# A change to a kernel

A Trainium2 kernel in raw Bass. Each change is traced through the code before it is run; then its result is given, and at the end why.

## The inputs

From the reference program:

~~~python
kernel_name = 'mk_prb_d1_jaxref_r2_45f734'
_drawn_inputs = setup_inputs
def setup_inputs(seed: int=0):
    np.random.seed(seed)
    _w = jnp.asarray
    def _L0_attn_setup():
        import jax, jax.numpy as jnp
        import numpy as np
        NUM_HEADS = 16
        WINDOW = 64
        def _rel_pos_bias(rel_bias, window):
            coords = jnp.arange(window)
            rel = coords[:, None] - coords[None, :] + (window - 1)
            bias = rel_bias[rel]
            return jnp.transpose(bias, (2, 0, 1))
        key = jax.random.key(seed)
        ks = jax.random.split(key, 5)
        B, S, D = (8, 2048, 512)
        x = jax.random.normal(ks[0], (B, S, D), dtype=jnp.float32)
        qkv_w = jax.random.normal(ks[1], (D, 3 * D), dtype=jnp.float32) * (1.0 / np.sqrt(D))
        qkv_b = jnp.zeros((3 * D,), dtype=jnp.float32)
        proj_w = jax.random.normal(ks[2], (D, D), dtype=jnp.float32) * (1.0 / np.sqrt(D))
        proj_b = jnp.zeros((D,), dtype=jnp.float32)
        rel_bias = jax.random.normal(ks[3], (2 * WINDOW - 1, NUM_HEADS), dtype=jnp.float32) * 0.02
        return {'x': x, 'qkv_w': qkv_w, 'qkv_b': qkv_b, 'proj_w': proj_w, 'proj_b': proj_b, 'rel_bias': rel_bias}
    _L0_attn_in = _L0_attn_setup()
    def _L0_ffn_setup():
        import jax, jax.numpy as jnp
        import numpy as np
        B, T, C, H, E = (4, 1024, 512, 1024, 8)
        CAPACITY_FACTOR = 1.0
        key = jax.random.key(seed)
        ks = jax.random.split(key, 5)
        scale = 0.02
        return {'x': jax.random.normal(ks[0], (B, T, C), dtype=jnp.float32), 'Wg': jax.random.normal(ks[1], (E, C), dtype=jnp.float32) * scale, 'W1': jax.random.normal(ks[2], (E, H, C), dtype=jnp.float32) * scale, 'W2': jax.random.normal(ks[3], (E, C, H), dtype=jnp.float32) * scale, 'W3': jax.random.normal(ks[4], (E, H, C), dtype=jnp.float32) * scale}
    _L0_ffn_in = _L0_ffn_setup()
    _d = {'L0_attn_x': _L0_attn_in['x'], 'L0_attn_qkv_w': _L0_attn_in['qkv_w'], 'L0_attn_qkv_b': _L0_attn_in['qkv_b'], 'L0_attn_proj_w': _L0_attn_in['proj_w'], 'L0_attn_proj_b': _L0_attn_in['proj_b'], 'L0_attn_rel_bias': _L0_attn_in['rel_bias'], 'L0_ffn_Wg': _L0_ffn_in['Wg'], 'L0_ffn_W1': _L0_ffn_in['W1'], 'L0_ffn_W2': _L0_ffn_in['W2'], 'L0_ffn_W3': _L0_ffn_in['W3']}
    _x0 = _d['L0_attn_x']
    _d['L0_attn_x'] = jax.random.normal(jax.random.fold_in(jax.random.key(seed), 1), (2, 4096, 512), dtype=_x0.dtype)
    del _x0
    return _d
def setup_inputs(seed=0):
    import zlib
    import numpy as np
    out = dict(_drawn_inputs(seed))
    spreads = {'L0_attn_qkv_b': (0.0, 0.1), 'L0_attn_proj_b': (0.0, 0.1)}
    factors = {'L0_attn_rel_bias': 27.386,
     'L0_ffn_Wg': 8.0,
     'L0_ffn_W1': 8.0,
     'L0_ffn_W2': 8.0,
     'L0_ffn_W3': 8.0}
    for name, (base, spread) in spreads.items():
        noise = np.random.default_rng([zlib.crc32(name.encode()), seed]).standard_normal(out[name].shape)
        drawn = base * np.exp(spread * noise) if base else spread * noise
        out[name] = jnp.asarray(drawn.astype(out[name].dtype))
    for name, factor in factors.items():
        out[name] = (out[name] * factor).astype(out[name].dtype)
    return out
~~~

## The kernel

This version passes the check below. Parts that the changes do not touch are left out, as marked.

~~~python
from contextlib import ExitStack
import concourse.bass as bass
from concourse import mybir
from concourse.alu_op_type import AluOpType as ALU
ACT = mybir.ActivationFunctionType
AX = mybir.AxisListType
F32 = mybir.dt.float32
F32R = mybir.dt.float32r
BF16 = mybir.dt.bfloat16
I32 = mybir.dt.int32
U32 = mybir.dt.uint32
P = 128
N = 8192
C = 512
KC = C // P
T = 512
NCH = N // T
TT = T // P
W = 64
HD = 32
H = C // HD
G = 4
E = 8
F = 1024
FM = F // P
CAP = N // E
NT = N // P
NS = CAP // P
GATE_COLS = 32
HG = 8
GROUPS = NT // HG
SCALE = HD ** -0.5
# ... lines 33 to 37 left out
class Lists:
    def __init__(self, nc, ctx):
        def sb(name, shape, dt=F32):
            return ctx.enter_context(nc.sbuf_tensor(name, shape, dt))
# ... lines 42 to 52 left out
        self.x_in, self.x_res, self.xn = (sb(n, [P, TT, C]) for n in ("x_in", "x_res", "xn"))
# ... lines 54 to 63 left out
def places_one_hot(nc, dve, k, e):
    v = nc.vector
    if not isinstance(e, int) or e >= 1:
        dve.wait_ge(k.hot_mm, GROUPS * e)
# ... lines 68 to 77 left out
def slots_one_hot(nc, dve, k, e, g):
    if not isinstance(e, int) or e >= 1 or g >= 2:
        dve.wait_ge(k.hot_mm, GROUPS * e + g - 1)
    nc.vector.tensor_tensor(k.hot_b[:, g % 2, :, :],
                            k.slot_b[:, bass.ds(e, 1), HG * g:HG * (g + 1)].rearrange("p o t -> p (o t)").unsqueeze(2).to_broadcast([P, HG, P]),
                            k.iota_b[:, :].unsqueeze(1).to_broadcast([P, HG, P]), ALU.is_equal).then_inc(k.hot_ready, 1)
def compact(nc, pe, k, bank, e, g):
    if g == 0:
        pe.wait_ge(k.values_ready, e + 1)
    pe.wait_ge(k.hot_ready, GROUPS * e + g + 1)
# ... lines 88 to 92 left out
def take_sums(nc, dve, k, bank, e):
    dve.wait_ge(k.hot_mm, GROUPS * (e + 1))
    nc.vector.tensor_copy(k.got[:, :, :].rearrange("p v a -> p (v a)"), bank[:, 0:5 * NS]).then_inc(k.got_ready, 1)
def expert_list(nc, dve, k, e, par, scattered=None):
# ... lines 97 to 100 left out
    v.scalar_tensor_tensor(k.idx_f[:, :], k.got[:, 1, :], float(P), k.got[:, 0, :], ALU.mult, ALU.add).then_inc(k.list_step, 1)
    v.tensor_tensor(k.got[:, 2, :], k.got[:, 2, :], k.got[:, 3, :], ALU.add).then_inc(k.list_step, 1)
    dve.wait_ge(k.list_step, STEPS * e + 3)
    v.tensor_copy(k.idx[par][:, :], k.idx_f[:, :]).then_inc(k.idx_ready, 1)
    v.tensor_tensor(k.weight[par][:, :], k.got[:, 2, :], k.got[:, 4, :], ALU.add).then_inc(k.list_step, 1)
def gather(nc, pool, k, xn_rows, par, tile0):
    pool.nop(nofuse=True)
    for t in range(TT):
        nc.gpsimd.indirect_dma_start(
            out=k.x_in[:, t, :], out_offset=None, in_=xn_rows,
            in_offset=bass.IndirectOffsetOnAxis(ap=k.idx[par][:, tile0 + t:tile0 + t + 1], axis=0)).then_inc(k.xg_in, 16)
def attention_block(nc, d, lists):
    ctx = ExitStack()
    with ctx:
        def sb(name, shape, dt=F32):
            return ctx.enter_context(nc.sbuf_tensor(name, shape, dt))
        def sem(name):
            return ctx.enter_context(nc.semaphore(name))
        wqk_hi, wqk_lo = sb("wqk_hi", [P, 2 * G, KC, P], F32R), sb("wqk_lo", [P, 2 * G, KC, P], F32R)
        wv_hi, wv_lo = sb("wv_hi", [P, KC, C], F32R), sb("wv_lo", [P, KC, C], F32R)
        wp_hi, wp_lo = sb("wp_hi", [P, KC, C], F32R), sb("wp_lo", [P, KC, C], F32R)
        wg = sb("wg", [P, KC, GATE_COLS])
        rel = sb("rel", [P, H, W])
        qk_bias, v_bias, p_bias = sb("qk_bias", [P, 2 * G]), sb("v_bias", [P, C]), sb("p_bias", [P, C])
        ident, x_in, x_res, xn = lists.ident, lists.x_in, lists.x_res, lists.xn
        stats, mv = sb("stats", [P, TT, 6]), sb("mv", [P, TT, 2])
        veps, rstd, power = sb("veps", [P, TT]), sb("rstd", [P, TT]), sb("power", [P, TT])
# ... lines 128 to 138 stand in the diff
        gate_s, above, ties, upto, exps = (sb(n, [P, T]) for n in ("gate_s", "above", "ties", "upto", "exps"))
        pos = ties
        hits = sb("hits", [P, 3, T], BF16)
        ones_row = sb("ones_row", [P, T])
        same, earlier = sb("same", [P, P]), sb("earlier", [P, P])
        top, top_e, top_row, one = sb("top", [P, 1]), sb("top_e", [1, E]), sb("top_row", [1, P]), sb("one", [1, 1])
        pattern, cand, flip, thr = (sb(n, [P, 3], I32) for n in ("pattern", "cand", "flip", "thr"))
        key, kept_i, kept, reach = sb("key", [P, 1], I32), sb("kept_i", [P, 1], I32), sb("kept", [P, 1]), sb("reach", [P, 3])
        cnt, room, esum = sb("cnt", [P, 3]), sb("room", [P, 2]), sb("esum", [P, 1])
        pos_i = hits[:, 0:2, :].bitcast(I32).rearrange("p a b -> p (a b)")
        part_i = sb("part_i", [P, T], I32)
        RAW = [x_res[:, 0:2, :].rearrange("p a b -> p (a b)"), x_res[:, 2:4, :].rearrange("p a b -> p (a b)"),
               pn_sb[:, :, :, :].rearrange("p t h k -> p (t h k)")]
        ps = ctx.enter_context(nc.psum_tensor("ps", [P, 8, 512], F32))
        QB, KB, SP, OT = 0, 1, 2, 4
        V_BANK, P_BANK, X_BANK, G_BANK = (5, 6, 7, 5), (6, 7, 5, 6), (7, 5, 6, QB), 5
        LAST_BANK = (6, 7, 6, 7)
# ... lines 156 to 161 stand in the diff
        consts = sem("consts")
        x_loaded, xn_ready, xn_stored = sem("x_loaded"), sem("xn_ready"), sem("xn_stored")
        stat_ready, mv_ready, veps_ready, rstd_ready = sem("stat_ready"), sem("mv_ready"), sem("veps_ready"), sem("rstd_ready")
        xt_mm, xt_hi_ready, xt_ready = sem("xt_mm"), sem("xt_hi_ready"), sem("xt_ready")
        gate_mm, gate_sb_ready, gate_stored, scores_in = sem("gate_mm"), sem("gate_sb_ready"), sem("gate_stored"), sem("scores_in")
        top_rows, top_t_mm, top_row_ready, top_mm, top_ready = (sem(n) for n in (
            "top_rows", "top_t_mm", "top_row_ready", "top_mm", "top_ready"))
        exps_ready, select_step, part_counts, count_mm, gt_eq_ready, room_mm = (sem(n) for n in (
            "exps_ready", "select_step", "part_counts", "count_mm", "gt_eq_ready", "room_mm"))
        chosen_ready, base_mm, total_part, total_mm, pos_ready, wgt_ready, pos_t_mm, wgt_t_mm = (sem(n) for n in (
            "chosen_ready", "base_mm", "total_part", "total_mm", "pos_ready", "wgt_ready", "pos_t_mm", "wgt_t_mm"))
        wgt_copied, wgt_part_ready, wgt_rest_ready = sem("wgt_copied"), sem("wgt_part_ready"), sem("wgt_rest_ready")
        q_mm, k_mm, q_ready = sem("q_mm"), sem("k_mm"), sem("q_ready")
        ka_ready, kb_ready = sem("ka_ready"), sem("kb_ready")
        v_mm, v_ready = sem("v_mm"), sem("v_ready")
        s_mm, s_ready, max_ready, sub_ready = sem("s_mm"), sem("s_ready"), sem("max_ready"), sem("sub_ready")
        exp_ready, sum_ready, rec_ready, norm_ready = sem("exp_ready"), sem("sum_ready"), sem("rec_ready"), sem("norm_ready")
        pt_mm, pta_ready, ptb_ready = sem("pt_mm"), sem("pta_ready"), sem("ptb_ready")
# ... lines 180 to 182 left out
        def raw_units():
# ... lines 184 to 188 left out
            for (hi, lo), src, u in order:
                c0 = slice(1024 * u, 1024 * (u + 1))
                yield src[:, c0], hi[:, c0], lo[:, c0]
# ... lines 192 to 195 left out
        def _(sp):
# ... lines 197 to 199 left out
            for u, (src, _, _) in enumerate(units):
                if u == 2:
                    for dst, const in ((rel[:, :, :], d["rel"]), (qk_bias[:, :], d["qkb"]),
                                       (v_bias[:, :], d["vb"]), (p_bias[:, :], d["pb"]),
# ... lines 204 to 207 left out
                sp.dma_start(RAW[u % 3], src).then_inc(raw_in[u % 3], 16)
# ... lines 209 to 242 left out
            sp.wait_ge(gate_stored, 64 * NCH)
            for j, term in enumerate((gate_s, above, ties, upto)):
                sp.dma_start(term[:, :], d["gate"][j]).then_inc(scores_in, 16)
            store_out(NCH - 2)
            load_res(NCH - 1)
            sp.wait_ge(xn_stored, 16 * NCH)
            sp.wait_ge(xt_mm, KC * NCH)
            for u in range(2):
                sp.dma_start(lists.raw[u], d["w13"][0, u]).then_inc(lists.w_in[u], 16)
            store_out(NCH - 1)
        @block.gpsimd
        def _(pool):
# ... lines 255 to 260 stand in the diff
            for j in range(3):
                nc.gpsimd.memset(pattern[:, j:j + 1], j + 1).then_inc(consts, 1)
            wide = dict(allow_small_or_imprecise_dtypes=True)
            nc.gpsimd.iota(lists.iota_b[:, :], [[1, P]], 0, 0, **wide).then_inc(consts, 1)
# ... lines 265 to 271 stand in the diff
                pool.wait_ge(veps_ready, c + 1)
                nc.gpsimd.tensor_tensor(rstd[:, :], veps[:, :], power[:, :], ALU.pow).then_inc(rstd_ready, 1)
            def residual(c):
                pool.wait_ge(res_loaded, 16 * (c + 1))
                nc.gpsimd.tensor_tensor(x_res[:, :, :], x_res[:, :, :],
                                        p_bias[:, :].unsqueeze(1).to_broadcast([P, TT, C]), ALU.add).then_inc(res_ready, 1)
            def softmax(s):
                pool.wait_ge(max_ready, s + 1)
                nc.gpsimd.tensor_tensor(s_sb[:, :, :, :], s_sb[:, :, :, :],
                                        s_max[:, :].rearrange("p (t h) -> p t h", t=TT).unsqueeze(3)
                                        .to_broadcast([P, TT, 4, W]), ALU.subtract).then_inc(sub_ready, 1)
                pool.wait_ge(rec_ready, s + 1)
                if not isinstance(s, int) or s >= 1:
                    pool.wait_ge(pt_mm, 2 * s)
                nc.gpsimd.tensor_tensor(pn_sb[:, :, :, :], p_sb[:, :, :, :],
                                        s_rec[:, :].rearrange("p (t h) -> p t h", t=TT).unsqueeze(3)
                                        .to_broadcast([P, TT, 4, W]), ALU.mult).then_inc(norm_ready, 1)
            def chunk(c, first=False, last=False):
                if not first:
                    softmax(G * c - 1)
                if not last:
                    layernorm_rstd(c + 1)
                softmax(G * c)
                if not first:
                    pool.wait_ge(const_in, 96)
# ... lines 297 to 303 stand in the diff
            with pool.Fori(1, NCH - 1) as c:
                chunk(c)
            chunk(NCH - 1, last=True)
            softmax(G * NCH - 1)
            residual(NCH - 1)
            for j in range(2):
                pool.wait_ge(wgt_part_ready, j + 1)
                nc.gpsimd.tensor_tensor(lists.wgt[:, :, :], lists.wgt[:, :, :], lists.wgt_parts[:, :, :, j], ALU.subtract).then_inc(wgt_rest_ready, 1)
            pool.wait_ge(xn_ready, TT * NCH)
            pool.wait_ge(lists.idx_ready, 1)
            gather(nc, pool, lists, d["xn_rows"], 0, 0)
        @block.scalar
        def _(act):
            def split_hi(u):
                act.wait_ge(raw_in[u % 3], 16 * (u // 3 + 1))
                nc.scalar.activation(units[u][1], RAW[u % 3], ACT.Copy).then_inc(raw_hi, 1)
            def xt_hi_part(c):
                for k in range(KC):
                    act.wait_ge(xt_mm, KC * c + k + 1)
                    nc.scalar.activation(xt_hi[:, k, :], ps[:, X_BANK[k], :], ACT.Copy).then_inc(xt_hi_ready, 1)
            def step(s, g, c, scores, qk, pv, next_x, both=False):
                if qk:
                    act.wait_ge(q_mm, s + 1)
                    if scores:
# ... lines 328 to 342 stand in the diff
                if qk:
                    act.wait_ge(k_mm, s + 1)
                    for h in range(4 if both else 2):
                        r = slice(HD * h, HD * (h + 1))
                        i = nc.scalar.activation(k_diag[r, :, h, :], ps[r, KB, :].rearrange("p (w k) -> p w k", k=W),
                                                 ACT.Identity, bias=qk_bias[r, G + g:G + g + 1])
                        if h == 1:
                            i.then_inc(ka_ready, 1)
                        if h == 3:
                            i.then_inc(kb_ready, 1)
                if next_x:
                    xt_hi_part(c + 1)
                if pv:
                    act.wait_ge(o_mm, s - 1)
                    m = (g + 2) % G
                    if m == 0 and not (isinstance(s, int) and s < 6):
                        act.wait_ge(p_mm, TT * (c if g == 2 else c + 1))
                    nc.scalar.activation(ot_hi[:, m, :], ps[:, OT, :], ACT.Copy).then_inc(o_hi_ready, 1)
            def chunk(c, first=False):
                for g in range(G):
                    s = G * c + g
                    step(s, g, c, scores=not (first and g == 0), qk=True, pv=not (first and g < 2), next_x=(g == 3))
            split_hi(0)
            split_hi(1)
            xt_hi_part(0)
# ... lines 368 to 374 stand in the diff
            for g in range(G):
                step(G * (NCH - 1) + g, g, NCH - 1, scores=True, qk=True, pv=True, next_x=False, both=True)
                if g == 2:
                    act.wait_ge(top_ready, 1)
                    nc.scalar.activation(exps[:, :], gate_s[:, :], ACT.Exp, bias=top[:, 0:1]).then_inc(exps_ready, 1)
            step(G * NCH, 0, NCH, scores=True, qk=False, pv=True, next_x=False, both=True)
            step(G * NCH + 1, 1, NCH, scores=False, qk=False, pv=True, next_x=False, both=True)
            act.wait_ge(wgt_t_mm, 1)
            for e in range(E):
                i = nc.scalar.activation(lists.wgt[:, e, :].rearrange("p (c j) -> p c j", j=TT),
                                         ps[:, WGT_T, :].rearrange("p (j c e) -> p e c j", j=TT, e=E)[:, e], ACT.Copy)
            i.then_inc(wgt_copied, 1)
            act.wait_ge(wgt_copied, 1)
            for j in range(3):
                if j >= 1:
                    act.wait_ge(wgt_rest_ready, j)
                nc.scalar.activation(lists.wgt_parts[:, :, :, j], lists.wgt[:, :, :], ACT.Copy).then_inc(wgt_part_ready, 1)
        @block.tensor
        def _(pe):
            def xt(c):
                pe.wait_ge(xn_ready, TT * (c + 1))
                for k in range(KC):
                    if isinstance(c, int) and c == 1 and k == 0:
                        pe.wait_ge(v_ready, TT)
# ... lines 399 to 413 left out
            def scores(s):
# ... lines 415 to 417 left out
                if not isinstance(s, int) or s >= 2:
                    pe.wait_ge(pta_ready, s - 1)
                    pe.wait_ge(ptb_ready, s - 1)
                for t in range(TT):
                    for j in range(4):
                        w = 2 * t + j // 2
                        i = nc.tensor.matmul(ps[32 * j:32 * (j + 1), SP + t // 2, 256 * (t % 2):256 * (t % 2 + 1)],
# ... lines 425 to 443 left out
            def project_v(c, t, last=False):
                bank = (LAST_BANK if last else V_BANK)[t]
                if t == 0:
                    pe.wait_ge(gate_sb_ready, c + 1)
                if last and t >= 2:
                    pe.wait_ge(v_ready, TT * c + t - 1)
                elif t == 3:
                    pe.wait_ge(v_ready, TT * c + 1)
# ... lines 452 to 455 left out
            def probs_t(s):
                pe.wait_ge(norm_ready, s + 1)
                if isinstance(s, int) and s == G * NCH - 1:
                    pe.wait_ge(pta_ready, s)
                    pe.wait_ge(ptb_ready, s)
                else:
                    pe.wait_ge(s_ready, 2 * s + 4)
                for t in range(TT):
                    for hp in range(2):
                        i = nc.tensor.transpose(ps[:, SP + t // 2, 256 * (t % 2) + P * hp:256 * (t % 2) + P * (hp + 1)],
                                                pn_sb[:, t, 2 * hp:2 * hp + 2, :].rearrange("p h k -> p (h k)"), ident[:, :])
                    if t % 2:
                        i.then_inc(pt_mm, 1)
            def pv(s, m):
                pe.wait_ge(pta_ready, s + 1)
# ... lines 471 to 485 stand in the diff
                if t == 0:
                    pe.wait_ge(o_ready, G * (c + 1))
                    if isinstance(c, int) and c == NCH - 1:
                        pe.wait_ge(out_ready, TT * c)
                    else:
                        pe.wait_ge(v_ready, TT * (c + 2))
                elif last and t >= 2:
                    pe.wait_ge(out_ready, TT * c + t - 1)
                elif t == 3:
                    pe.wait_ge(out_ready, TT * c + 1)
                for k in range(KC):
                    i = split3(nc, ps[:, bank, :], ot_hi[:, k, P * t:P * (t + 1)], ot_lo[:, k, P * t:P * (t + 1)],
                               wp_hi[:, k, :], wp_lo[:, k, :], k == 0, k == KC - 1)
                i.then_inc(p_mm, 1)
            def chunk(c, first=False):
                s = G * c
                if not first:
                    scores(s - 1)
                if first:
# ... lines 505 to 509 left out
                if not first:
                    probs_t(s - 2)
                project_k(s, 0)
                if not first:
# ... lines 514 to 521 left out
                if not first:
# ... lines 523 to 525 left out
                if not first:
# ... lines 527 to 533 left out
                if not first:
# ... lines 535 to 539 left out
                pe.wait_ge(v_ready, TT * (c + 1))
                pv(s, 0)
                if not first:
# ... lines 543 to 554 left out
            def last_chunk():
# ... lines 556 to 586 left out
                pe.wait_ge(v_ready, TT * (c + 1))
# ... lines 588 to 608 left out
                    i = nc.tensor.transpose(ps[:, POS_T, P * t:P * (t + 1)], pos[:, P * t:P * (t + 1)], ident[:, :])
                i.then_inc(pos_t_mm, 1)
                probs_t(s + 3)
                pe.wait_ge(total_part, 1)
                pe.wait_ge(out_ready, TT * c)
                row_matmul(ps[:, TOTAL, 0:1], same[:, :], esum[:, :]).then_inc(total_mm, 1)
                pv(s + 3, 3)
                pe.wait_ge(wgt_ready, 1)
                for t in range(TT):
                    i = nc.tensor.transpose(ps[:, WGT_T, P * t:P * (t + 1)], exps[:, P * t:P * (t + 1)], ident[:, :])
                i.then_inc(wgt_t_mm, 1)
                for t in range(TT):
                    project_out(c, t, last=True)
# ... lines 622 to 628 stand in the diff
                chunk(c)
            last_chunk()
        @block.vector
        def _(dve):
            def split_lo(u):
                _, hi, lo = units[u]
                dve.wait_ge(raw_hi, u + 1)
                nc.vector.tensor_tensor(lo, RAW[u % 3], hi.bitcast(F32), ALU.subtract).then_inc(raw_lo, 1)
            def layernorm_stats(c):
                if isinstance(c, int) and c == 0:
                    dve.wait_ge(x_first_in, 16)
                else:
# ... lines 641 to 647 left out
                dve.nop(nofuse=True)
# ... lines 649 to 652 left out
                nc.vector.tensor_scalar(veps[:, :], mv[:, :, 1], EPS, None, ALU.add).then_inc(veps_ready, 1)
# ... lines 654 to 671 left out
            def scale_and_bias(s, m):
                for b in range(2):
# ... lines 674 to 676 left out
                    nc.vector.scalar_tensor_tensor(
                        s_sb[:, 2 * b:2 * b + 2, :, :].rearrange("p t h k -> p t (h k)"),
                        ps[:, SP + b, :].rearrange("p (t n) -> p t n", t=2), SCALE,
                        rel[:, 4 * m:4 * m + 4, :].rearrange("p h k -> p (h k)").unsqueeze(1).to_broadcast([P, 2, 4 * W]),
                        ALU.mult, ALU.add).then_inc(s_ready, 1)
                dve.wait_ge(s_ready, 2 * s + 2)
                nc.vector.tensor_reduce(s_max[:, :], s_sb[:, :, :, :].rearrange("p t h k -> p (t h) k"), AX.X, ALU.max).then_inc(max_ready, 1)
            def normaliser(s):
                dve.wait_ge(exp_ready, s + 1)
                nc.vector.tensor_reduce(s_sum[:, :], p_sb[:, :, :, :].rearrange("p t h k -> p (t h) k"), AX.X, ALU.add).then_inc(sum_ready, 1)
                dve.wait_ge(sum_ready, s + 1)
                if not isinstance(s, int) or s >= 1:
                    dve.wait_ge(norm_ready, s)
                nc.vector.reciprocal(s_rec[:, :], s_sum[:, :]).then_inc(rec_ready, 1)
            def finish_rows(c, t, last=False):
                if t == 0:
                    dve.wait_ge(res_ready, c + 1)
                dve.wait_ge(p_mm, TT * c + t + 1)
                nc.vector.tensor_tensor(x_res[:, t, :], ps[:, (LAST_BANK if last else P_BANK)[t], :], x_res[:, t, :],
                                        ALU.add).then_inc(out_ready, 1)
            def probs_t_part(s):
# ... lines 698 to 704 stand in the diff
                    r = slice(HD * h, HD * (h + 1))
                    i = nc.vector.tensor_scalar(k_diag[r, :, h, :], ps[r, KB, :].rearrange("p (w k) -> p w k", k=W),
                                                qk_bias[r, G + g:G + g + 1], None, ALU.add)
                i.then_inc(kb_ready, 1)
            def v_part(c, t, last=False):
# ... lines 710 to 724 stand in the diff
            def chunk(c, first=False):
                s = G * c
                if not first:
                    scale_and_bias(s - 1, 3)
                    probs_t_part(s - 2)
                    normaliser(s - 1)
                k_part(s, 0)
                if first:
                    v_part(c, 0)
                    v_part(c, 1)
                else:
                    o_lo_part(s - 2, 2)
# ... lines 737 to 739 left out
                if not first:
# ... lines 741 to 744 left out
                if not first:
                    o_lo_part(s - 1, 3)
                for t in range(2 if first else 0, TT):
                    v_part(c, t)
                scale_and_bias(s + 1, 1)
                if not first:
# ... lines 751 to 756 left out
                if not first:
# ... lines 758 to 773 left out
            def take_bits(i):
                dve.wait_ge(count_mm, i + 1)
                then(v.tensor_scalar(reach[:, :], ps[:, SEARCH, 0:3], float(CAP), 0.0, ALU.is_ge, ALU.add, accum_out=kept[:, :]))
                then(v.tensor_copy(kept_i[:, :], kept[:, :]))
                then(v.scalar_tensor_tensor(key[:, :], kept_i[:, :], 30 - 2 * i, key[:, :], ALU.logical_shift_left, ALU.bitwise_or))
            def search(i):
# ... lines 780 to 784 left out
                for j in range(3):
                    n = v.tensor_scalar(hits[:, j, :], gate_s[:, :], thr[:, j:j + 1].bitcast(F32), 0.0, ALU.is_ge, ALU.add,
                                        accum_out=cnt[:, j:j + 1])
                n.then_inc(part_counts, 1)
            def last_chunk():
# ... lines 790 to 796 left out
                then(v.tensor_tensor(gate_s[:, :], gate_s[:, :], above[:, :], ALU.add))
                then(v.tensor_tensor(ties[:, :], ties[:, :], upto[:, :], ALU.add))
                then(v.tensor_tensor(gate_s[:, :], gate_s[:, :], ties[:, :], ALU.add))
# ... lines 800 to 831 left out
                v.tensor_scalar(above[:, :], gate_s[:, :], bound, 0.0, ALU.is_gt, ALU.add, accum_out=cnt[:, 0:1]).then_inc(gt_eq_ready, 1)
                v.tensor_scalar(ties[:, :], gate_s[:, :], bound, 0.0, ALU.is_equal, ALU.add, accum_out=cnt[:, 1:2]).then_inc(gt_eq_ready, 1)
# ... lines 834 to 836 left out
                then(v.tensor_tensor_scan(upto[:, :], ones_row[:, :], ties[:, :], 0.0, ALU.mult, ALU.add))
                dve.wait_ge(room_mm, 2)
                then(v.tensor_scalar(room[:, 0:1], ps[:, SEARCH, 0:1], -1.0, float(CAP), ALU.mult, ALU.add))
                then(v.tensor_tensor(room[:, 1:2], room[:, 0:1], ps[:, SEARCH, 1:2], ALU.subtract))
                then(v.scalar_tensor_tensor(ties[:, :], upto[:, :], room[:, 1:2], ties[:, :], ALU.is_le, ALU.mult))
                v.scalar_tensor_tensor(above[:, :], above[:, :], 1.0, ties[:, :], ALU.mult, ALU.add,
# ... lines 843 to 845 left out
                then(v.tensor_tensor_scan(upto[:, :], ones_row[:, :], above[:, :], 0.0, ALU.mult, ALU.add))
                dve.wait_ge(base_mm, 1)
                then(v.tensor_scalar(room[:, 0:1], ps[:, SEARCH, 2:3], -1.0 - N, None, ALU.add))
                then(v.scalar_tensor_tensor(upto[:, :], upto[:, :], room[:, 0:1], above[:, :], ALU.add, ALU.mult))
                v.tensor_scalar(pos[:, :], upto[:, :], float(N), None, ALU.add).then_inc(pos_ready, 1)
# ... lines 851 to 872 left out
                dve.wait_ge(xt_mm, KC * NCH)
                slots_one_hot(nc, dve, lists, 0, 0)
                o_lo_part(s + 3, 3)
                slots_one_hot(nc, dve, lists, 0, 1)
                places_one_hot(nc, dve, lists, 0)
                dve.wait_ge(wgt_part_ready, 3)
                weights_one_hot(nc, dve, lists, 0)
                for g in range(2, GROUPS):
                    slots_one_hot(nc, dve, lists, 0, g)
                take_sums(nc, dve, lists, ps[:, SEARCH, :], 0)
                expert_list(nc, dve, lists, 0, 0)
                finish_rows(c, 0, last=True)
# ... lines 885 to 890 stand in the diff
            layernorm_apply(0)
            split_lo(0)
            split_lo(1)
            xt_lo_part(0)
            for u in range(2, V_SPLIT):
                split_lo(u)
            gate_rows(0)
# ... lines 898 to 904 stand in the diff
            last_chunk()
def expert_block(nc, d, lists):
    ctx = ExitStack()
    with ctx:
        def sb(name, shape, dt=F32):
            return ctx.enter_context(nc.sbuf_tensor(name, shape, dt))
        def sem(name):
            return ctx.enter_context(nc.semaphore(name))
        HALVES = 2
        w13_hi, w13_lo = sb("w13_hi", [P, FM, 2, KC, P], F32R), sb("w13_lo", [P, FM, 2, KC, P], F32R)
        w2_hi, w2_lo = sb("w2_hi", [P, FM, C], F32R), sb("w2_lo", [P, FM, C], F32R)
        h_hi, h_lo = sb("h_hi", [P, FM, T], F32R), sb("h_lo", [P, FM, T], F32R)
# ... lines 917 to 920 left out
        ps = ctx.enter_context(nc.psum_tensor("ps_e", [P, 8, 512], F32))
# ... lines 922 to 928 left out
        UNITS = FM + FM // 2
        def unit_views(u):
            if u < FM:
                return [w[:, u, :, :, :].rearrange("p a b c -> p (a b c)") for w in (w13_hi, w13_lo)]
            v = 2 * (u - FM)
            return [w[:, v:v + 2, :].rearrange("p a b -> p (a b)") for w in (w2_hi, w2_lo)]
        AHEAD = UNITS - FM
        def first_splits(e):
            return [(e, u) for u in range(AHEAD, UNITS)]
        @block.sync
        def _(sp):
            def load_unit(e, u):
# ... lines 941 to 943 left out
                src = d["w13"][e, u] if u < FM else d["w2"][e, u - FM]
                sp.dma_start(raw[u % 2], src).then_inc(w_in[u % 2], 16)
# ... lines 946 to 951 left out
        def _(pool):
            def gather_half(q, par, tile0, e_idx):
                pool.wait_ge(lists.idx_ready, e_idx)
                pool.wait_ge(xgt_mm, KC * q)
                gather(nc, pool, lists, d["xn"], par, tile0)
            def scatter(q, par, tile0):
                for t in range(TT):
# ... lines 959 to 961 left out
                    pool.nop(nofuse=True)
                    nc.gpsimd.indirect_dma_start(
                        out=d["out"], out_offset=bass.IndirectOffsetOnAxis(ap=lists.idx[par][:, tile0 + t:tile0 + t + 1], axis=0),
                        in_=y[:, t, :], in_offset=None, compute_op=ALU.add).then_inc(scattered, 16)
            pool.wait_ge(lists.out_stored, 16 * NCH)
            def expert(e, par, first=False, last=False):
                q = HALVES * e
                gather_half(q + 1, par, TT, e + 1)
                if not first:
                    scatter(q - 1, 1 - par, TT)
                if not last:
                    gather_half(q + 2, 1 - par, 0, e + 2)
                scatter(q, par, 0)
            expert(0, 0, first=True)
# ... lines 976 to 984 left out
        def _(act):
            def split_hi(e, u):
                n = UNITS * e + u
                act.wait_ge(w_in[u % 2], 16 * (UNITS // 2 * e + u // 2 + 1))
                if not isinstance(e, int) or e >= 1:
                    if u < FM:
                        act.wait_ge(up3_mm, FM * (HALVES * e - 1) + u + 1)
                    else:
                        act.wait_ge(y_mm, TT * HALVES * e)
                nc.scalar.activation(unit_views(u)[0], raw[u % 2], ACT.Copy).then_inc(w_hi_ready, 1)
            def xgt_hi_part(q):
                for k in range(KC):
                    act.wait_ge(xgt_mm, KC * q + k + 1)
                    nc.scalar.activation(xgt_hi[:, k, :], ps[:, k, :], ACT.Copy).then_inc(xgt_hi_ready, 1)
            def half(e, q, hf, par, splits, last=False):
                for m in range(FM):
                    n = FM * q + m
                    act.wait_ge(up1_mm, n + 1)
                    if not isinstance(n, int) or n >= 2:
                        act.wait_ge(hm_ready, n - 1)
                    nc.scalar.activation(silu[:, m % 2, :], ps[:, 2 * (m % 2), :], ACT.Silu).then_inc(silu_ready, 1)
                    act.wait_ge(hm_ready, n + 1)
                    if not isinstance(q, int) or q >= 1:
                        if m < FM - 1:
                            act.wait_ge(down_mm, (FM - 1) * (q - 1) + m + 1)
                        else:
                            act.wait_ge(y_mm, TT * q)
                    nc.scalar.activation(h_hi[:, m, :], hm[:, m % 2, :], ACT.Copy).then_inc(h_hi_ready, 1)
                    if m < len(splits):
                        split_hi(*splits[m])
                if not last:
                    xgt_hi_part(q + 1)
                for t in range(TT):
                    act.wait_ge(y_mm, TT * q + t + 1)
                    if t == 0 and isinstance(q, int) and q == 0:
                        act.wait_ge(lists.out_stored, 16 * NCH)
                    elif t == 0:
                        act.wait_ge(scattered, 16 * TT * q)
                    s = TT * hf + t
                    nc.scalar.activation(y[:, t, :], ps[:, DOWN + t, :], ACT.Copy, scale=weight[par][:, s:s + 1]).then_inc(y_ready, 1)
            def expert(e, par, first=False, last=False):
                q = HALVES * e
                half(e, q, 0, par, first_splits(0) if first else [(e, FM + i) for i in range(FM // 2)])
                half(e, q + 1, 1, par, [] if last else [(e + 1, i) for i in range(FM)], last=last)
# ... lines 1029 to 1032 left out
            expert(0, 0, first=True)
# ... lines 1034 to 1040 left out
        def _(pe):
            def xgt(q):
                pe.wait_ge(lists.xg_in, 16 * TT * (q + 1))
                for k in range(KC):
                    if k % 2 == 0 and (not isinstance(q, int) or q >= 1):
                        pe.wait_ge(hm_ready, FM * q - 1 + k // 2)
# ... lines 1047 to 1049 left out
            def up(q, e, first_half, next_list=False):
                pe.wait_ge(xgt_ready, KC * (q + 1))
                for m in range(FM):
                    if first_half:
                        pe.wait_ge(w_ready, UNITS * e + m + 1)
                    if m >= 2:
                        pe.wait_ge(hm_ready, FM * q + m - 1)
# ... lines 1057 to 1065 left out
            def down(q, e, first_half, next_list=False, tiles=(range(TT),)):
# ... lines 1067 to 1070 left out
                for some in tiles:
                    for k in range(FM):
                        pe.wait_ge(h_ready, FM * q + k + 1)
                        if first_half and k % 2 == 0:
                            pe.wait_ge(w_ready, UNITS * e + FM + k // 2 + 1)
                        for t in some:
                            sl = slice(P * t, P * (t + 1))
                            i = split3(nc, ps[:, DOWN + t, :], h_hi[:, k, sl], h_lo[:, k, sl], w2_hi[:, k, :], w2_lo[:, k, :],
                                       k == 0, k == FM - 1)
                            if k == FM - 1:
                                i.then_inc(y_mm, 1)
                        if k < FM - 1:
# ... lines 1083 to 1093 left out
            expert(0)
            with pe.Fori(1, E - 1) as e:
                expert(e)
            expert(E - 1, last=True)
        @block.vector
        def _(dve):
            v = nc.vector
            def split_lo(e, u):
                n = UNITS * e + u
                dve.wait_ge(w_hi_ready, n + 1)
                hi, lo = unit_views(u)
                v.tensor_tensor(lo, raw[u % 2], hi.bitcast(F32), ALU.subtract).then_inc(w_ready, 1)
            def xgt_lo_part(q):
# ... lines 1107 to 1113 stand in the diff
                    v.tensor_tensor(h_lo[:, m, :], hm[:, m % 2, :], h_hi[:, m, :].bitcast(F32), ALU.subtract).then_inc(h_ready, 1)
# ... lines 1115 to 1123 stand in the diff
                    dve.wait_ge(silu_ready, n + 1)
                    dve.wait_ge(up3_mm, n + 1)
                    v.tensor_tensor(hm[:, m % 2, :], ps[:, 2 * (m % 2) + 1, :], silu[:, m % 2, :], ALU.mult).then_inc(hm_ready, 1)
                    lo(m)
                    if m < len(splits):
# ... lines 1129 to 1135 stand in the diff
                if second_next:
                    places_one_hot(nc, dve, lists, e + 2)
                    weights_one_hot(nc, dve, lists, e + 2)
                half(q + 1, [] if last else [(e + 1, i) for i in range(FM)])
                if not last:
                    xgt_lo_part(q + 2)
            split_lo(0, 0)
            xgt_lo_part(0)
            for u in range(1, AHEAD):
                split_lo(0, u)
            expert(0, 0, first=True)
            expert(1, 1)
# ... lines 1148 to 1152 left out
def build_kernel(nc, x, wqk, wv, wp, wg, rel, qkb, vb, pb, same, earlier, w13, w2, out):
    ctx = ExitStack()
    with ctx:
        lists = Lists(nc, ctx)
        xn = nc.dram_tensor("xn_rows", [N, C], F32, kind="Internal").ap()
# ... lines 1158 to 1164 left out
def kernel(L0_attn_x, L0_attn_qkv_w, L0_attn_qkv_b, L0_attn_proj_w, L0_attn_proj_b, L0_attn_rel_bias,
# ... lines 1166 to 1173 left out
    dist = np.arange(W)[:, None] - np.arange(W)[None, :] + W - 1
    rel = np.asarray(L0_attn_rel_bias)[dist].transpose(0, 2, 1)
    w13 = np.stack([np.asarray(L0_ffn_W1), np.asarray(L0_ffn_W3)], 1)
    w13 = w13.reshape(E, 2, FM, P, KC, P).transpose(0, 2, 5, 1, 4, 3)
    w2 = np.asarray(L0_ffn_W2).reshape(E, C, FM // 2, 2, P).transpose(0, 2, 4, 3, 1)
    r = np.arange(P)
    arrays = {
        "x": x.reshape(N, C),
        "wqk": rows(L0_attn_qkv_w)[:, :, :2 * C].reshape(P, KC, 2, G, P).transpose(0, 3, 2, 1, 4).reshape(P, -1),
        "wv": rows(L0_attn_qkv_w)[:, :, 2 * C:].reshape(P, -1),
# ... lines 1184 to 1186 left out
        "qkb": qkv_b[:2 * C].reshape(2 * G, P).T,
        "vb": np.broadcast_to(qkv_b[2 * C:], (P, C)),
        "pb": np.broadcast_to(np.asarray(L0_attn_proj_b), (P, C)),
        "same": (r[:, None] % E == r[None, :] % E).astype(np.float32),
        "earlier": ((r[:, None] % E == r[None, :] % E) & (r[:, None] < r[None, :])).astype(np.float32),
        "w13": w13.reshape(E, FM, P, 2 * KC * P),
        "w2": w2.reshape(E, FM // 2, P, 2 * C),
# ... lines 1194 to 1198 left out
    args.append(nc.dram_tensor("out_rows", (N, C), F32, kind="ExternalOutput").ap())
# ... lines 1200 to 1202 left out
~~~

## The check

Each version is built for the chip and then run in the instruction-level simulator with its race detector on. The run must end, and the outputs must be finite and agree with the reference within bounds. A version can fail by a data race, a semaphore race, a deadlock, NaN or inf, wrong values, a read of memory that it has not written, or a refusal by the build. The simulator fills memory that was never written with NaN and refuses most reads of bytes that still belong to an earlier tile.

## Change 1, to the kernel above

~~~diff
--- before.py
+++ after.py
@@ -128,11 +128,11 @@
         xt_hi, xt_lo = sb("xt_hi", [P, KC, T], F32R), sb("xt_lo", [P, KC, T], F32R)
         q_sb = sb("q_sb", [P, T])
         k_diag = sb("k_diag", [P, T // W, G, W])
-        v_sb = sb("v_sb", [P, TT, 2, C // 2])
+        v_sb = sb("v_sb", [P, TT, C])
         s_sb = sb("s_sb", [P, TT, 4, W])
         p_sb = sb("p_sb", [P, TT, 4, W])
         pn_sb = sb("pn_sb", [P, TT, 4, W])
-        pt_sb = sb("pt_sb", [P, TT, 2, P])
+        pt_diag = sb("pt_diag", [P, TT, 4, P])
         s_max, s_sum, s_rec = sb("s_max", [P, 16]), sb("s_sum", [P, 16]), sb("s_rec", [P, 16])
         ot_hi, ot_lo = sb("ot_hi", [P, G, T], F32R), sb("ot_lo", [P, G, T], F32R)
         g_sb = sb("g_sb", [P, T])
@@ -156,6 +156,9 @@
         SEARCH, TOTAL, POS_T, WGT_T = 5, 6, KB, QB
         s_bank = ps[:, SP:SP + 2, :].rearrange("p b (t h k) -> p (b t) h k", t=2, h=4)
         x_first_in, wg_in = sem("x_first_in"), sem("wg_in")
+        def diagonal_blocks(par):
+            src = ps[W * par:W * (par + 1), SP:SP + 2, :].rearrange("p b (t hp w q) -> p (b t) hp w q", t=2, hp=2, w=2)
+            return [(pt_diag[W * w:W * (w + 1), :, par::2, W * w:W * (w + 1)], src[:, :, :, w, :]) for w in range(2)]
         const_in = sem("const_in")
         raw_in = [sem(f"raw_in_{i}") for i in range(3)]
         raw_hi, raw_lo = sem("raw_hi"), sem("raw_lo")
@@ -255,6 +258,7 @@
             nc.gpsimd.memset(ident[:, :], 0.0).then_inc(consts, 1)
             nc.gpsimd.memset(power[:, :], -0.5).then_inc(consts, 1)
             nc.gpsimd.memset(k_diag[:, :, :, :], 0.0).then_inc(consts, 1)
+            nc.gpsimd.memset(pt_diag[:, :, :, :], 0.0).then_inc(consts, 1)
             nc.gpsimd.memset(ones_row[:, :], 1.0).then_inc(consts, 1)
             nc.gpsimd.memset(one[:, :], 1.0).then_inc(consts, 1)
             nc.gpsimd.memset(key[:, :], 0).then_inc(consts, 1)
@@ -265,7 +269,7 @@
             nc.gpsimd.iota(lists.iota_a[:, :], [[1, NS]], 0, 0, **wide).then_inc(consts, 1)
             nc.gpsimd.iota(lists.iota_t[:, :], [[1, NT]], 0, 0, **wide).then_inc(consts, 1)
             nc.gpsimd.iota(lists.iota_p[:, :], [[0, 1]], 0, 1, **wide).then_inc(consts, 1)
-            pool.wait_ge(consts, 9)
+            pool.wait_ge(consts, 10)
             nc.gpsimd.affine_select(out=ident[:, :], in_=ident[:, :], compare_op=ALU.not_equal, fill=1.0,
                                     base=0, pattern=[[-1, P]], channel_multiplier=1).then_inc(consts, 1)
             def layernorm_rstd(c):
@@ -297,7 +301,7 @@
                     residual(c - 1)
                 softmax(G * c + 1)
                 softmax(G * c + 2)
-            pool.wait_ge(consts, 14)
+            pool.wait_ge(consts, 15)
             layernorm_rstd(0)
             pool.wait_ge(raw_lo, ALL_SPLIT)
             chunk(0, first=True)
@@ -328,15 +332,16 @@
                         act.wait_ge(s_mm, 2 * s)
                     nc.scalar.activation(q_sb[:, :], ps[:, QB, :], ACT.Identity, bias=qk_bias[:, g:g + 1]).then_inc(q_ready, 1)
                 if pv:
-                    act.wait_ge(pt_mm, 2 * (s - 2) + 1)
+                    act.wait_ge(pt_mm, 2 * (s - 2) + 2)
                     if not isinstance(s, int) or s >= 3:
                         act.wait_ge(o_mm, s - 2)
-                    nc.scalar.activation(pt_sb[:, 0:2, :, :].rearrange("p t h q -> p (t h q)"), ps[:, SP, :],
-                                         ACT.Copy).then_inc(pta_ready, 1)
+                    for out, src in diagonal_blocks(0):
+                        i = nc.scalar.activation(out, src, ACT.Copy)
+                    i.then_inc(pta_ready, 1)
                     if both:
-                        act.wait_ge(pt_mm, 2 * (s - 2) + 2)
-                        nc.scalar.activation(pt_sb[:, 2:4, :, :].rearrange("p t h q -> p (t h q)"), ps[:, SP + 1, :],
-                                             ACT.Copy).then_inc(ptb_ready, 1)
+                        for out, src in diagonal_blocks(1):
+                            i = nc.scalar.activation(out, src, ACT.Copy)
+                        i.then_inc(ptb_ready, 1)
                 if scores:
                     act.wait_ge(sub_ready, s)
                     nc.scalar.activation(p_sb[:, :, :, :], s_sb[:, :, :, :], ACT.Exp).then_inc(exp_ready, 1)
@@ -368,7 +373,7 @@
             for u in range(2, ALL_SPLIT):
                 split_hi(u)
             act.wait_ge(const_in, 96)
-            act.wait_ge(consts, 14)
+            act.wait_ge(consts, 15)
             chunk(0, first=True)
             with act.Fori(1, NCH - 1) as c:
                 chunk(c)
@@ -471,15 +476,11 @@
                 pe.wait_ge(ptb_ready, s + 1)
                 if not isinstance(s, int) or s >= 1:
                     pe.wait_ge(o_ready, s)
-                pe.nop(nofuse=True)
-                for t in range(TT):
-                    for w in range(2):
-                        for h in range(4):
-                            r = slice(W * (h % 2), W * (h % 2 + 1))
-                            col = HD * (2 * m + h // 2)
-                            i = nc.tensor.matmul(ps[HD * h:HD * (h + 1), OT, P * t + W * w:P * t + W * (w + 1)],
-                                                 v_sb[r, t, w, col:col + HD], pt_sb[r, t, h // 2, W * w:W * (w + 1)],
-                                                 start=True, stop=True)
+                for t in range(TT):
+                    for h in range(4):
+                        col = HD * (4 * m + h)
+                        i = nc.tensor.matmul(ps[HD * h:HD * (h + 1), OT, P * t:P * (t + 1)],
+                                             v_sb[:, t, col:col + HD], pt_diag[:, t, h, :], start=True, stop=True)
                 i.then_inc(o_mm, 1)
             def project_out(c, t, last=False):
                 bank = (LAST_BANK if last else P_BANK)[t]
@@ -622,7 +623,7 @@
                     if t == 1:
                         for g in range(GROUPS):
                             compact(nc, pe, lists, ps[:, SEARCH, :], 0, g)
-            pe.wait_ge(consts, 14)
+            pe.wait_ge(consts, 15)
             xt(0)
             chunk(0, first=True)
             with pe.Fori(1, NCH - 1) as c:
@@ -698,7 +699,9 @@
                 dve.wait_ge(pt_mm, 2 * s + 2)
                 if not isinstance(s, int) or s >= 1:
                     dve.wait_ge(o_mm, s)
-                nc.vector.tensor_copy(pt_sb[:, 2:4, :, :].rearrange("p t h q -> p (t h q)"), ps[:, SP + 1, :]).then_inc(ptb_ready, 1)
+                for out, src in diagonal_blocks(1):
+                    i = nc.vector.tensor_copy(out, src)
+                i.then_inc(ptb_ready, 1)
             def k_part(s, g):
                 dve.wait_ge(k_mm, s + 1)
                 for h in (2, 3):
@@ -710,15 +713,8 @@
                 if t == 0 and (not isinstance(c, int) or c >= 1):
                     dve.wait_ge(o_mm, G * c)
                 dve.wait_ge(v_mm, TT * c + t + 1)
-                for w in range(2):
-                    for par in range(2):
-                        src = slice(W * w, W * (w + 1))
-                        heads = "p (hp par d) -> p par hp d"
-                        i = nc.vector.tensor_tensor(
-                            v_sb[W * par:W * (par + 1), t, w, :].rearrange("p (hp d) -> p hp d", d=HD),
-                            ps[src, (LAST_BANK if last else V_BANK)[t], :].rearrange(heads, par=2, d=HD)[:, par],
-                            v_bias[src, :].rearrange(heads, par=2, d=HD)[:, par], ALU.add)
-                i.then_inc(v_ready, 1)
+                nc.vector.tensor_tensor(v_sb[:, t, :], ps[:, (LAST_BANK if last else V_BANK)[t], :], v_bias[:, :],
+                                        ALU.add).then_inc(v_ready, 1)
             def o_lo_part(s, m):
                 dve.wait_ge(o_hi_ready, s + 1)
                 nc.vector.tensor_tensor(ot_lo[:, m, :], ps[:, OT, :], ot_hi[:, m, :].bitcast(F32), ALU.subtract).then_inc(o_ready, 1)
@@ -885,6 +881,8 @@
                 finish_rows(c, 1, last=True)
                 places_one_hot(nc, dve, lists, 1)
                 weights_one_hot(nc, dve, lists, 1)
+                slots_one_hot(nc, dve, lists, 1, 0)
+                slots_one_hot(nc, dve, lists, 1, 1)
                 finish_rows(c, 2, last=True)
                 finish_rows(c, 3, last=True)
             layernorm_stats(0)
@@ -898,7 +896,7 @@
             for u in range(V_SPLIT, ALL_SPLIT):
                 split_lo(u)
             dve.wait_ge(const_in, 96)
-            dve.wait_ge(consts, 14)
+            dve.wait_ge(consts, 15)
             chunk(0, first=True)
             with dve.Fori(1, NCH - 1) as c:
                 chunk(c)
@@ -1107,7 +1105,7 @@
                 for k in range(KC):
                     dve.wait_ge(xgt_hi_ready, KC * q + k + 1)
                     v.tensor_tensor(xgt_lo[:, k, :], ps[:, k, :], xgt_hi[:, k, :].bitcast(F32), ALU.subtract).then_inc(xgt_ready, 1)
-            def half(q, splits, lists_of=None):
+            def half(q, splits, lists_of=None, first=False):
                 def lo(m):
                     n = FM * q + m
                     dve.wait_ge(h_hi_ready, n + 1)
@@ -1115,9 +1113,11 @@
                 for m in range(FM):
                     n = FM * q + m
                     if lists_of is not None:
-                        if m == 0:
+                        if m == 0 and not first:
                             slots_one_hot(nc, dve, lists, lists_of, 0)
-                        if m < GROUPS - 1:
+                        if m == 0 and first:
+                            pass
+                        elif m < GROUPS - 1:
                             slots_one_hot(nc, dve, lists, lists_of, m + 1)
                         else:
                             take_sums(nc, dve, lists, ps[:, LISTS, :], lists_of)
@@ -1129,7 +1129,7 @@
                         split_lo(*splits[m])
             def expert(e, par, first=False, last=False, second_next=True):
                 q = HALVES * e
-                half(q, first_splits(0) if first else [(e, FM + i) for i in range(FM // 2)], lists_of=None if last else e + 1)
+                half(q, first_splits(0) if first else [(e, FM + i) for i in range(FM // 2)], lists_of=None if last else e + 1, first=first)
                 if not last:
                     expert_list(nc, dve, lists, e + 1, 1 - par, scattered)
                 xgt_lo_part(q + 1)
~~~

### Trace

1. The diff, hunk by hunk.
 - `v_sb` becomes [P, TT, C]; `pt_sb` [P, TT, 2, P] becomes `pt_diag` [P, TT, 4, P].
 - `diagonal_blocks(par)` pairs PSUM banks SP, SP+1 with `pt_diag` blocks.
 - A Pool memset of `pt_diag` adds one `consts` increment; Pool's wait 9 becomes 10.
 - The wait for 14 becomes 15 on Pool, ScalarE, TensorE and VectorE.
 - ScalarE's `step` waits `pt_mm` 2(s-2)+2 and copies `diagonal_blocks(0)`, plus `diagonal_blocks(1)` under `both`.
 - `pv`: 16 full-K matmuls into bank OT; a nop goes.
 - `probs_t_part` copies `diagonal_blocks(1)`; `v_part` becomes one add.
 - VectorE's last chunk gains `slots_one_hot(1, 0)` and `(1, 1)`; `half` gains `first`, which skips those two for list 1.

2. Constants. Memsets: ident, power, k_diag, ones_row, one, key and three of pattern make 9; `pt_diag` makes 10. Four iotas (b, a, t, p) make 14, and the affine_select 15. Could `consts >= 10` be met without the ident memset? All increments come from Pool, whose queue is strict FIFO, and ident is among the first ten. The four waits all read 15, so each means everything is done. ScalarE and VectorE pass 15 before their first `chunk`, so no diagonal copy precedes the zeroing. Closed.

3. Block geometry. `probs_t` puts tile t, pair hp at bank SP + t//2, column 256(t%2) + 128hp, rows (head in pair, key). The split `(t hp w q)` of 512 columns gives 2·2·2·64, and (b t) has strides 512 and 256, so it merges to four tiles. For par=1, w=0 the source is partitions 64..127, [64, 4, 2, 64]; the output is `pt_diag[0:64, :, 1::2, 0:64]`, also [64, 4, 2, 64]. Head 2hp+1 lands at index 2hp+1. Key k of window w goes to partition 64w+k, query q to column 64w+q. The other two 64x64 blocks of each head keep the memset zeros, since no printed instruction writes them.

4. Legality. Input and output start at partitions 0 or 64 and span 64. Is a shift from 64 to 0 allowed? The removed `v_part` did this on VectorE, with source 64w and output 64par. On ScalarE the operand is likewise an independent start address with a channel count. The Trainium skill's SBUF page describes an operand as a start address, step/count pairs and one channel count, with partitions from dim 0. Three free dimensions fit the 4-D pattern. Fp32 reads of PSUM are allowed on both engines.

5. Value of `pv`. `v_part` writes `v_sb[:, t, :]` with tokens on partitions and column 32·head + d. For m=3, h=2, col = 32·14 = 448, head 14. The old column was 32(6+1) inside parity 0, pair 7, again head 14. Contracting over 128 partitions, queries of window 0 meet zeros at partitions 64..127, so only their own 64 keys count. The zeros are real, and all `v_sb` rows are finite after `v_ready`. Output: partitions 32h..32h+31, 128 columns. Each matmul starts and stops alone, so clearing its bank and quadrant bits harms no open sum.

6. Do ScalarE and VectorE collide on the banks, now that both read SP and SP+1? ScalarE reads partitions 0..63, quadrants 0 and 1; VectorE reads 64..127, quadrants 2 and 3. The Trainium skill's PSUM page says different quadrants of one bank may be accessed at once and were measured clean. Their output regions differ in head parity (0::2 against 1::2), so no bytes overlap.

7. TensorE against these reads. Two `pt_mm` increments come per s, after t=1 and t=3. ScalarE at step s=5 waits 2·3+2 = 8, meaning all of probs 3; VectorE's `probs_t_part(3)` waits 8 too. `scores(5)` then needs `pta_ready` and `ptb_ready` at 4, that is, both copies of probs 3, so neither bank is overwritten early. `probs_t(63)`, with G·NCH = 64, waits both at 63. Could the longer `pt_mm` wait hang? `probs_t` has no wait inside its loop, so the second increment follows the first.

8. Reuse of `pt_diag`. ScalarE at s waits `o_mm >= s-2`, which is `pv(s-3)` done; VectorE's `probs_t_part(s)` waits `o_mm >= s`. Both cover the previous reader; at the first copy there is none. In the `both` branch ScalarE makes both copies after the same wait. Each semaphore rides on the second copy of a FIFO engine, covering the first.

9. The removed `pe.nop(nofuse=True)`. Does a wait go with it? The three waits on `pta_ready`, `ptb_ready` and `o_ready` remain before the first matmul. With one row group there is no later matmul in another row tile writing OT. `v_sb` reuse: `v_part(c, 0)` waits `o_mm >= G*c`, so all four `pv` of chunk c-1 have read it; `v_ready` still rises once per tile.

10. Early one-hots. `take_sums` for list 0 already waited `hot_mm >= 8`. `slots_one_hot(1,0)` needs 7 and `(1,1)` needs 8, so both pass at once and neither half of `hot_b` is still being read. `hot_ready` goes 8 to 10. In expert 0, m=0 passes; m=1 does g=2 with `hot_mm >= 9`, met by compact(1, 0), which needs `hot_ready >= 9`. m=6 does g=7, m=7 the sums. Total 16, as before. For `expert(1, 1)` `first` is False, so all eight groups are issued.

11. Space. `v_sb` stays 8192 bytes; `pt_diag` is 8192 against 4096. The printed attention tensors come to about 164 KiB and the three x buffers add 24 KiB; the definitions of the other list tensors are left out, so the total cannot be formed. The growth of 4096 bytes is an open risk only against unseen lines.

12. Weighing: geometry, waits, counts and quadrants all close. The riskiest new access is the two engines sharing banks SP and SP+1, closed by the slice `ps[W * par:W * (par + 1), SP:SP + 2, :]` together with the two waits in `scores`. The remaining doubt is the 4 KiB of SBUF. The forecast is that it passes.

Verdict before the run: it passes the check (chance of passing: 82 in 100).

### Result

The version passed the check.

## Why change 1 passed

A near version failed with a data race:

~~~text
PsumBankConflict: PSUM bank conflict (core 0): Activation READ(ps) and the earlier DVE READ(ps) both use PSUM bank 2, partitions 64-95, and nothing orders them: the earlier instruction is DVE instruction #56 and engine Activation is only synchronized with DVE instructions through #54.
Prior Instruction I-2238 : DVE TensorCopy wait:S[pt_mm]>=2 out=[dt.float32@pt_diag_set+131264:[[2048, 64], [256, 8], [1, 64]]] in=[dt.float32@ps_set+263232:[[4096, 64], [128, 8], [1, 64]]]  update:S[ptb_ready]++1
[cut]
~~~

From that version to this one:

~~~diff
--- before.py
+++ after.py
@@ -157,7 +157,7 @@
         s_bank = ps[:, SP:SP + 2, :].rearrange("p b (t h k) -> p (b t) h k", t=2, h=4)
         x_first_in, wg_in = sem("x_first_in"), sem("wg_in")
-        def diagonal_copy(copy, par, w):
-            return copy(pt_diag[W * w:W * (w + 1), :, par::2, W * w:W * (w + 1)],
-                        ps[W * par:W * (par + 1), SP:SP + 2, :].rearrange("p b (t hp w q) -> p (b t) hp w q", t=2, hp=2, w=2)[:, :, :, w, :])
+        def diagonal_blocks(par):
+            src = ps[W * par:W * (par + 1), SP:SP + 2, :].rearrange("p b (t hp w q) -> p (b t) hp w q", t=2, hp=2, w=2)
+            return [(pt_diag[W * w:W * (w + 1), :, par::2, W * w:W * (w + 1)], src[:, :, :, w, :]) for w in range(2)]
         const_in = sem("const_in")
         raw_in = [sem(f"raw_in_{i}") for i in range(3)]
@@ -336,9 +336,11 @@
                     if not isinstance(s, int) or s >= 3:
                         act.wait_ge(o_mm, s - 2)
-                    for par, w in ((0, 0), (0, 1), (1, 0)):
-                        i = diagonal_copy(lambda out, src: nc.scalar.activation(out, src, ACT.Copy), par, w)
+                    for out, src in diagonal_blocks(0):
+                        i = nc.scalar.activation(out, src, ACT.Copy)
                     i.then_inc(pta_ready, 1)
                     if both:
-                        diagonal_copy(lambda out, src: nc.scalar.activation(out, src, ACT.Copy), 1, 1).then_inc(ptb_ready, 1)
+                        for out, src in diagonal_blocks(1):
+                            i = nc.scalar.activation(out, src, ACT.Copy)
+                        i.then_inc(ptb_ready, 1)
                 if scores:
                     act.wait_ge(sub_ready, s)
@@ -698,5 +700,7 @@
                 if not isinstance(s, int) or s >= 1:
                     dve.wait_ge(o_mm, s)
-                diagonal_copy(nc.vector.tensor_copy, 1, 1).then_inc(ptb_ready, 1)
+                for out, src in diagonal_blocks(1):
+                    i = nc.vector.tensor_copy(out, src)
+                i.then_inc(ptb_ready, 1)
             def k_part(s, g):
                 dve.wait_ge(k_mm, s + 1)
~~~

The riskiest place is the pair of PSUM banks SP and SP+1 (2 and 3), which ScalarE and VectorE now both read after the same `pt_mm` wait with nothing ordering the two engines. What keeps it right is the split by `par`: `src = ps[W * par:W * (par + 1), SP:SP + 2, :]`. ScalarE takes `diagonal_blocks(0)`, partitions 0..63 (quadrants 0 and 1); VectorE takes `diagonal_blocks(1)`, partitions 64..127 (quadrants 2 and 3). In the `both` branch ScalarE makes both copies itself.

The near version gave ScalarE `for par, w in ((0, 0), (0, 1), (1, 0))`, and VectorE only `(1, 1)`. Blocks (1, 0) and (1, 1) differ in columns but both read partitions 64..127. The message names exactly that: an Activation read and DVE instruction I-2238, `wait:S[pt_mm]>=2`, on bank 2, partitions 64-95, with nothing ordering them.

The deciding rule comes from a skill page, and the message agrees: two engines may not touch one bank and 32-partition quadrant at once, two reads included, even at disjoint columns; different quadrants are clean. On trn2 such a collision is a measured hardware error, so the near version could harm a chip run where the two reads overlap in time (that kernel's own chip run: not run).

The trace in hindsight. Step 6 decided it: ScalarE in quadrants 0 and 1, VectorE in 2 and 3, closed by the PSUM rule that the near version's message shows enforced. Step 11 rested on left-out lines and left the 4096 bytes of growth open; the build's acceptance settles that they fit. Step 4's partition shift from 64 to 0 on ScalarE rested on the operand encoding; the pass settles it for the check, on the chip not run.

To carry over. When a PSUM evacuation is divided between ScalarE and VectorE without a wait between them, check that their source slices fall in different 32-partition quadrants or different banks; disjoint columns do not suffice, even for reads.
